# A change to a kernel

A Trainium2 kernel in raw Bass. Each change is traced through the code before it is run; then its result is given, and at the end why.

## The inputs

From the reference program:

~~~python
kernel_name = 'mk_recurrent_d2_jaxref_r4_5af280'
~~~

The reference program's inputs, by name, type and shape:

~~~text
L0_attn_x: float32 [2, 2048, 256]
L0_attn_W_Q: float32 [256, 256]
L0_attn_W_K: float32 [256, 256]
L0_attn_W_V: float32 [256, 256]
L0_attn_W_o: float32 [256, 256]
L0_ffn_centroids: float32 [8, 256]
L0_ffn_ln_g: float32 [8, 256]
L0_ffn_ln_b: float32 [8, 256]
L0_ffn_w1: float32 [8, 1024, 256]
L0_ffn_b1: float32 [8, 1024]
L0_ffn_w2: float32 [8, 256, 1024]
L0_ffn_b2: float32 [8, 256]
L1_attn_Wqkv: float32 [256, 768]
L1_attn_bqkv: float32 [768]
L1_attn_Wproj: float32 [256, 256]
L1_attn_bproj: float32 [256]
L1_ffn_norm_weight: float32 [256]
L1_ffn_gate_weight: bfloat16 [8, 256]
L1_ffn_gate_bias: bfloat16 [8]
L1_ffn_mlp1_weight: bfloat16 [8, 512, 256]
L1_ffn_mlp1_bias: bfloat16 [8, 512]
L1_ffn_mlp2_weight: bfloat16 [8, 256, 256]
L1_ffn_mlp2_bias: bfloat16 [8, 256]
~~~

## The kernel

This version passes the check below. Parts that the changes do not touch are left out, as marked.

~~~python
from contextlib import ExitStack
import numpy as np
import concourse.bass as bass
from concourse import mybir
F32 = mybir.dt.float32
BF16 = mybir.dt.bfloat16
I32 = mybir.dt.int32
U32 = mybir.dt.uint32
ALU = mybir.AluOpType
ACT = mybir.ActivationFunctionType
AX = mybir.AxisListType
P = 128
D = 256
KD = D // P
H = 16
DH = D // H
HG = 4
NG = H // HG
GW = HG * DH
S = 2048
NB = 2
TS = S // P
NT = NB * TS
NU = NG * NB
# ... lines 25 to 30 left out
CH = 512
CT = CH // P
NC = S // CH
# ... lines 34 to 55 left out
class Core:
    def __init__(self, nc, stack):
        self.nc, self.stack, self.held = nc, stack, []
    def sb(self, name, shape, dt=F32, stack=None):
        return (stack or self.stack).enter_context(self.nc.sbuf_tensor(name, shape, dt))
    def ps(self, name, cols, dt=F32, stack=None):
        return (stack or self.stack).enter_context(self.nc.psum_tensor(name, [P, cols], dt))
    def sem(self, name):
        return self.stack.enter_context(self.nc.semaphore(name))
    def phase_sem(self, name):
        self.held.append(self.nc.alloc_semaphore(name))
# ... lines 67 to 73 left out
def bc(ap, axis, n):
    ap = ap.unsqueeze(axis)
    shape = list(ap.shape)
    shape[axis] = n
    return ap.to_broadcast(shape)
def load_constants(core, T):
    nc = core.nc
    T.cst = core.sb("cst", [P, C_COLS])
    T.idb = core.sb("idb", [P, P], BF16)
    T.half_id = core.sb("half_id", [P, 2, P], BF16)
    T.half_mask = core.sb("half_mask", [P, 2, P], BF16)
    T.zero = core.sb("zero", [P, D])
    T.idf = T.cst[:, C_ID:C_ID + P]
# ... lines 87 to 114 left out
def norm_project(core, T, L, x_dram, w_dram, X):
# ... lines 116 to 121 left out
    with ExitStack() as st:
        sb = lambda n, s, d=F32: core.sb(f"a{L}_{n}", s, d, st)
        ps = lambda n, c, d=F32: core.ps(f"a{L}_{n}", c, d, st)
        sem = lambda n: core.phase_sem(f"a{L}_{n}")
# ... lines 126 to 136 left out
        psT = [ps(f"psT{k}", CH) for k in range(KD)]
        NQ = 4
        NV = 2 if L else 1
        psQ = [ps(f"psQ{i}", CH) for i in range(NQ)]
        psV = [ps(f"psV{i}", CH) for i in range(NV)]
# ... lines 142 to 163 left out
        if L:
# ... lines 165 to 171 left out
            turned = sem("turned")
# ... lines 173 to 175 left out
        else:
            cent = sb("cent", [P, KD, NE])
            psC = ps("psC", CH)
            scored = sem("scored")
# ... lines 180 to 184 left out
        with nc.Block() as block:
            @block.sync
            def _(sp):
# ... lines 188 to 202 left out
                def store_parts(c, blk):
                    n = NBLK * c + blk
                    sp.wait_ge(low, n + 1)
                    dst = T.qk_dram[batch(c)][blk // KD][
                        :, blk % KD * P:blk % KD * P + P, token(c):token(c) + CH]
                    if L:
                        dst = T.qk_dram[batch(c)][blk // KD][:, :, token(c):token(c) + CH]\
# ... lines 210 to 238 left out
            def _(dve):
# ... lines 240 to 263 left out
                def turn(c, blk):
                    n = NBLK * c + blk
                    tok = slice(token(c), token(c) + CH)
                    dve.wait_ge(projected, n // 2 + 1)
                    if n >= NR:
                        dve.wait_ge(low, n - NR + 1)
                    other = n ^ 1
                    dve.scalar_tensor_tensor(rest_[n % NR][:, :], psQ[n % NQ][:, :], bqk[:, blk:blk + 1],
                                             cosT[:, tok], ALU.add, ALU.mult)
                    dve.scalar_tensor_tensor(t2_[n % NR][:, :], psQ[other % NQ][:, :], bqk[:, blk ^ 1:(blk ^ 1) + 1],
                                             sinT[:, tok], ALU.add, ALU.mult).then_inc(turned, 1)
# ... lines 275 to 285 left out
                def leave_v(c, half):
# ... lines 287 to 290 left out
                    dst = vs[n % 2][:, :, :, :].rearrange("p g t c -> p t g c")
                    src = psV[n % NV][:, :].rearrange("p (t g c) -> p t g c", t=2, g=NG)
# ... lines 293 to 477 left out
def scores_of_layer1(core, T):
    nc = core.nc
    G = 4
    NGR = NT // G
    with ExitStack() as st:
        sb = lambda n, s, d=F32: core.sb(f"r_{n}", s, d, st)
        ps = lambda n, c, d=F32: core.ps(f"r_{n}", c, d, st)
        sem = lambda n: core.phase_sem(f"r_{n}")
# ... lines 486 to 493 left out
        psT = [ps(f"psT{u}", G * D, BF16) for u in range(2)]
# ... lines 495 to 501 left out
        copied = sem("copied")
        scored = sem("scored")
        left = sem("left")
        with nc.Block() as block:
# ... lines 506 to 511 left out
            def _(dve):
                dve.sem_inc(left, 2)
                dve.tensor_scalar(ms[:, :], T.ss[:, :], 1.0 / D, EPS, ALU.mult, ALU.add).then_inc(mean_ok, 1)
                dve.wait_ge(std_ok, 1)
                dve.reciprocal(rstd[:, :], std[:, :]).then_inc(rstd_ok, 1)
                dve.wait_ge(rstd_ok, 1)
                dve.wait_ge(tab_in, 48)
                for g in range(NGR + 2):
                    for t in range(G * g, G * g + G) if g < NGR else ():
                        dve.scalar_tensor_tensor(T.nf[:, t, :], T.nf[:, t, :], rstd[:, t:t + 1], nw[:, :],
                                                 ALU.mult, ALU.mult).then_inc(normed, 1)
                    if g >= 2:
                        dve.wait_ge(scored, g + 1)
                        dve.tensor_tensor(lg[:, G * (g - 2):G * (g - 1), :],
                                          psL[g % 2][:, 0:G * NE].rearrange("p (t e) -> p t e", e=NE),
                                          bc(gb[:, :], 1, G), ALU.add).then_inc(left, 1)
                dve.wait_ge(left, NGR + 2)
                dve.tensor_copy(T.aff[:, :, :], lg[:, :, :])
            @block.scalar
            def _(act):
                act.sem_inc(copied, 2)
                act.wait_ge(mean_ok, 1)
                act.activation(std[:, :], ms[:, :], ACT.Sqrt).then_inc(std_ok, 1)
                for g in range(NGR):
                    act.wait_ge(transposed, g + 1)
                    act.wait_ge(scored, g + 1)
                    act.copy(nT[g % 2][:, :], psT[g % 2][:, :]).then_inc(copied, 1)
            @block.tensor
            def _(pe):
                pe.sem_inc(scored, 2)
                pe.wait_ge(tab_in, 48)
                for g in range(NGR + 1):
                    if g < NGR:
                        pe.wait_ge(normed, G * g + G)
                        pe.wait_ge(copied, g + 1)
# ... lines 547 to 552 left out
                    if g:
                        pe.wait_ge(copied, g + 2)
                        pe.wait_ge(left, g)
# ... lines 556 to 560 left out
                        m.then_inc(scored, 1)
        core.end_phase()
def route(core, T, L):
    nc = core.nc
    NCH = L + 1
    NV = NCH * NT
    NS = (SLOT1 if L else SLOT0) + 2
    with ExitStack() as st:
        sb = lambda n, s, d=F32: core.sb(f"t{L}_{n}", s, d, st)
        ps = lambda n, c, d=F32: core.ps(f"t{L}_{n}", c, d, st)
        sem = lambda n: core.phase_sem(f"t{L}_{n}")
# ... lines 572 to 588 left out
        psS = ps("psS", 512)
        step = sem("step")
# ... lines 591 to 595 left out
        slot = T.cst[:, C_SLOT:C_SLOT + NS]
        pick = T.cst[:, C_PICK:C_PICK + NE]
        with nc.Block() as block:
            @block.vector
            def _(dve):
                done = [0]
                def then(ins):
                    done[0] += 1
                    ins.then_inc(step, 1)
                    dve.wait_ge(step, done[0])
# ... lines 606 to 619 left out
                src, sh, k = tot, 1, 0
                while sh < NV:
                    dst = run[k % 2]
                    dve.tensor_copy(dst[:, 0:sh, :], src[:, 0:sh, :])
                    then(dve.tensor_tensor(dst[:, sh:NV, :], src[:, sh:NV, :], src[:, 0:NV - sh, :], ALU.add))
                    src, sh, k = dst, 2 * sh, k + 1
# ... lines 626 to 631 left out
                while sh < NE:
                    dst = cum[j % 2]
# ... lines 634 to 676 left out
def load_expert_weights(T, eng, experts):
    for e in experts:
        eng.dma_start(T.w1[:, e, :, :], T.w1_dram[e].rearrange("(k p) f -> p k f", p=P)).then_inc(T.w_in[e], 16)
        eng.dma_start(T.w2[:, e, :, :], T.w2_dram[e].rearrange("(k p) d -> p k d", p=P)).then_inc(T.w_in[e], 16)
def experts0(core, T):
    nc = core.nc
    with ExitStack() as st:
        sb = lambda n, s, d=F32: core.sb(f"e0_{n}", s, d, st)
        ps = lambda n, c, d=F32: core.ps(f"e0_{n}", c, d, st)
        sem = lambda n: core.phase_sem(f"e0_{n}")
# ... lines 687 to 695 left out
        psT = ps("psT", 512)
# ... lines 697 to 717 left out
        with nc.Block() as block:
# ... lines 719 to 792 left out
            def _(pe):
# ... lines 794 to 813 left out
                def body(s, u, loads):
                    pe.wait_ge(h_ready, s + 2)
                    pe.wait_ge(hT_ready, s + 1)
                    for f in range(FC):
                        t = pe.transpose(psG[:, f * P:f * P + P], h[:, f * P:f * P + P], T.idf)
                    t.then_inc(h_turned, 1)
                    if isinstance(s, int) and s + 1 < NE:
                        pe.wait_ge(T.w_in[s + 1], 32)
                    layer1(1 - u, s + 1)
                    turn_x(u, s + 2, loads)
                    e = pe.value_load(T.eid[0:1, bass.ds(s, 1)], min_val=0, max_val=NE - 1)
                    pe.wait_ge(hT_ready, s + 2)
                    pe.wait_ge(y_ready, s + 1)
                    for f in range(FC):
                        m = pe.matmul(psY[:, 0:D], hT[:, f * P:f * P + P],
                                      w2f[:, bass.ds(e * (FC * D) + f * D, D)],
                                      start=(f == 0), stop=(f == FC - 1))
                    m.then_inc(result, 1)
# ... lines 832 to 841 left out
def experts1(core, T):
    nc = core.nc
    with ExitStack() as st:
        sb = lambda n, s, d=F32: core.sb(f"e1_{n}", s, d, st)
        ps = lambda n, c, d=F32: core.ps(f"e1_{n}", c, d, st)
        sem = lambda n: core.phase_sem(f"e1_{n}")
# ... lines 848 to 883 left out
        step = sem("step")
# ... lines 885 to 896 left out
        def over_pairs(eng, lo, hi, body):
            with eng.Fori(0, (hi - lo) // 2) as q:
                for v in range(2):
                    body(2 * q + (lo + v), (lo + v) % 2)
        def uses(n, u):
            return 8 * (n - u)
        with nc.Block() as block:
# ... lines 904 to 931 left out
            def _(dve):
                dve.sem_inc(clipped, 1)
                pair = psP[:, :].rearrange("p (s f) -> p s f", s=2)
                def activate(n, u):
                    def then(ins, k):
                        ins.then_inc(step, 1)
                        dve.wait_ge(step, 3 * n + k)
# ... lines 939 to 952 left out
            def _(act):
# ... lines 954 to 965 left out
                def second(n, u):
                    act.wait_ge(rest_ready, n + 1)
                    act.copy(parts[u][:, 1], r2[u][:, :, :]).then_inc(part2, 1)
# ... lines 969 to 973 left out
                def copy_y(n, u):
                    act.wait_ge(result, n + 2)
                    act.wait_ge(y_out[u], uses(n, u) + 16)
                    act.copy(y[u][:, :, :].rearrange("p s d -> p (s d)"), psY[u][:, :]).then_inc(y_ready, 1)
# ... lines 978 to 988 left out
                def body(n, u):
                    copy_x(n + 2, u)
                    sigmoid(n + 1)
                    copy_y(n - 1, 1 - u)
                    copy_a(n)
                    second(n + 1, 1 - u)
                    store_y(n - 1, 1 - u)
# ... lines 996 to 1002 left out
            def _(pe):
# ... lines 1004 to 1041 left out
                def layer2(n, u):
# ... lines 1043 to 1045 left out
                    for s, e in enumerate(es):
                        dst = psY[u][:, s * D:s * D + D]
# ... lines 1048 to 1060 left out
                def body(n, u):
                    layer1(n + 1, 1 - u)
                    turn_x(n + 2, u)
                    layer2(n - 1, 1 - u)
                    turn_a(n, u)
# ... lines 1066 to 1071 left out
def combine(core, T, L, O, x_dram, w_dram, out_dram):
    nc = core.nc
    NPAIR = NT // 2
    with ExitStack() as st:
        sb = lambda n, s, d=F32: core.sb(f"c{L}_{n}", s, d, st)
        ps = lambda n, c, d=F32: core.ps(f"c{L}_{n}", c, d, st)
        sem = lambda n: core.phase_sem(f"c{L}_{n}")
        two = lambda n, d=F32: [sb(f"{n}{v}", [P, 2, D], d) for v in range(2)]
        w = sb("w", [P, KD, D])
        bias = sb("bias", [P, D])
        RY = 4
        x = [sb(f"x{v}", [P, 2, D]) for v in range(RY)]
        xn = [sb(f"xn{v}", [P, 2, D]) for v in range(RY)]
        ya = [sb(f"ya{v}", [P, 2, D]) for v in range(RY)]
        yb = [sb(f"yb{v}", [P, 2, D]) for v in range(RY)]
        va2, vb2 = two("va"), two("vb")
# ... lines 1088 to 1100 stand in the diff
        y_in = [sem(f"y_in{v}") for v in range(RY)]
        alpha_ok = sem("alpha_ok")
# ... lines 1103 to 1111 stand in the diff
        added = sem("added")
        out = [sem(f"out{v}") for v in range(2)]
# ... lines 1114 to 1123 stand in the diff
            def _(sp):
                sp.dma_start(w[:, :, :], w_dram.rearrange("(k p) n -> p k n", p=P)).then_inc(w_in, 16)
                if L:
# ... lines 1127 to 1129 left out
                def load(p, w4):
                    sp.wait_ge(added, p + 1)
                    sp.dma_start(x[w4][:, :, :], pair(x_dram, p)).then_inc(x_in[w4], 16)
                    sp.wait_ge(mixed, p + 1)
                    sp.dma_start(xn[w4][:, :, :], pair(T.xn_dram, p)).then_inc(x_in[w4], 16)
                def body(p, w4, left):
                    v = w4 % 2
                    sp.wait_ge(added, p + RY + 1)
                    sp.dma_start(pair(out_dram, p), r[v][:, :, :]).then_inc(out[v], 16)
                    if left >= RY:
                        load(p + RY, w4)
# ... lines 1141 to 1143 left out
                for v in range(2):
                    sp.wait_ge(out[v], 16 * (NPAIR // 2 + 1))
            @block.gpsimd
            def _(pool):
                for t in range(NT):
                    p, u = t // 2, t % 2
                    pool.wait_ge(mixed, p + 1)
                    for c in range(L + 1):
                        k = c * NT + t
                        pool.indirect_dma_start(
                            out=(yb if c else ya)[p % RY][:, u, :], out_offset=None, in_=T.result_dram[L],
                            in_offset=bass.IndirectOffsetOnAxis(ap=T.pos[:, k:k + 1], axis=0))\
                            .then_inc(y_in[p % RY], 16)
            @block.vector
            def _(dve):
                dve.sem_inc(mixed, RY)
                dve.sem_inc(biased, 2)
                dve.sem_inc(added, RY)
                NSTEP = 3 if L else 2
                def mix(p, w4):
                    v = w4 % 2
                    va, vb, hb = va2[v], vb2[v], hb2[v]
                    def then(ins, k):
                        ins.then_inc(step, 1)
                        if k:
                            dve.wait_ge(step, NSTEP * p + k)
                    dve.wait_ge(x_in[w4], 32 // RY * (p - w4) + 32)
                    dve.wait_ge(y_in[w4], (L + 1) * (32 // RY * (p - w4) + 32))
# ... lines 1172 to 1194 left out
                def finish(p, w4):
                    v = w4 % 2
                    dve.wait_ge(product, p + 3)
                    dve.wait_ge(gated, p + 3)
                    scores = psS[v][:, :].rearrange("p (t d) -> p t d", t=2)
                    if L:
                        dve.tensor_tensor(s0[v][:, :, :], scores, bc(bias[:, :], 1, 2), ALU.add).then_inc(biased, 1)
# ... lines 1202 to 1205 left out
                    else:
                        dve.tensor_tensor(s1[v][:, :, :], scores, g[v][:, :, :], ALU.mult).then_inc(biased, 1)
                        dve.wait_ge(biased, p + 3)
                    dve.wait_ge(out[v], uses(p, v) + 16)
                    dve.tensor_tensor(r[v][:, :, :], s1[v][:, :, :], x[w4][:, :, :], ALU.add).then_inc(added, 1)
                def body(p, w4, left):
                    v = w4 % 2
                    if left >= 1:
                        mix(p + 1, (w4 + 1) % RY)
                    finish(p, w4)
                if L == 0:
                    dve.wait_ge(alpha_ok, 1)
                    dve.tensor_scalar(be[:, :], al[:, :], -1.0, 1.0, ALU.mult, ALU.add).then_inc(alpha_ok, 1)
                    dve.wait_ge(alpha_ok, 2)
                else:
                    dve.wait_ge(w_in, 32)
                mix(0, 0)
# ... lines 1223 to 1281 stand in the diff
PAIRS = HG // 2
NPB = 16
AHEAD_AT = HG * 75
AHEAD_FROM = HG * 60
LAG = 2
ORDER = '0m odd 0n odd 1m odd 2m 1n 2n 3m even 3n even V even'.split()
PIECES = [(c, i4, 2 * p + a, kc) for c in range(NC) for i4 in range(CT) for p in range(PAIRS)
          for kc in range(c + 1) for a in range(2)]
NPIECE = len(PIECES)
NGROUP = sum(CT * (c + 1) for c in range(NC))
def piece_tiles(c, i4, h, kc):
# ... lines 1293 to 1305 left out
def attention_plan(kind):
    if kind == "first":
        return maxima_steps(1, 0, chunk_end(1)) + [("lift", 1, 0), ("lift", 1, 1)]
    groups = [(c, j) for c in range(NC) for j in range(CT * (c + 1))]
    width = [HG * min(CT, CT * (c + 1) - j) for c, j in groups]
    at = [sum(width[:n]) for n in range(NGROUP + 1)]
# ... lines 1312 to 1314 left out
    def spread(which, first_piece, end_piece, lo, hi):
        pairs = [PIECES[n] for n in range(first_piece, end_piece, 2)]
        total, gone = sum(piece_tiles(*p) for p in pairs), 0
        for k, (c, i4, h, kc) in enumerate(pairs):
# ... lines 1319 to 1321 left out
            for side in range(2):
                beside[side][slot].append(("max", which, c, i4, h + side, kc))
            if first_piece + 2 * k + 2 == chunk_end(c):
                negates[slot].append(("negate", which, c))
                lifts[min(slot + 2, NGROUP - 1)].append(("lift", which, c))
            gone += w
    if kind == "head":
        spread(0, chunk_end(1), chunk_end(2), 0, HG * 22)
        spread(0, chunk_end(2), NPIECE, HG * 22, AHEAD_FROM)
    else:
        spread(0, AHEAD, NPIECE, 0, AHEAD_FROM)
# ... lines 1333 to 1339 stand in the diff
            value = ("value", 0) + groups[n - LAG]
        else:
            value = None if kind == "head" else ("value", -1) + groups[n - LAG]
        for token in ORDER:
            if token in ("even", "odd"):
# ... lines 1345 to 1347 left out
                plan += beside[side][n][done[side]:upto]
                done[side] = upto
            elif token == "V":
# ... lines 1351 to 1361 stand in the diff
        if value and value[3] == CT * (value[2] + 1) - 1:
# ... lines 1363 to 1369 stand in the diff
        self.steps, self.score_slot = [], {}
        ns = nm = 0
        for s in attention_plan(kind):
            if s[0] == "open":
                self.score_slot[s[1:]] = ns
            slot = self.score_slot[s[1:]] if s[0] in ("open", "close") else \
# ... lines 1376 to 1382 stand in the diff
    def fills_s(self, slot):
        return self.scores - self.last_s if slot == self.last_s else 1
    def fills_m(self, slot):
        return self.maxima - self.last_m if slot == self.last_m else 1
def attention(core, T, L, O):
    nc = core.nc
    first, head, body, tail = (Plan(k) for k in ("first", "head", "body", "tail"))
    plan_of = lambda m: head if m == 0 else tail if m == NU - 1 else body
    before_s = lambda m: first.scores + (head.scores + (m - 1) * body.scores if m else 0)
    before_m = lambda m: first.maxima + (head.maxima + (m - 1) * body.maxima if m else 0)
    with ExitStack() as st:
        sb = lambda n, s, d=F32: core.sb(f"s{L}_{n}", s, d, st)
        ps = lambda n, c, d=F32: core.ps(f"s{L}_{n}", c, d, st)
        sem = lambda n: core.phase_sem(f"s{L}_{n}")
        raw = [sb(f"raw{u}", [P, TS, GW]) for u in range(2)]
        va = [sb(f"va{u}", [P, TS, HG, 32]) for u in range(2)]
        if L:
            qX, kX, qY, kY = ([sb(f"{n}{u}", [P, PAIRS, S], BF16) for u in range(2)] for n in ("qX", "kX", "qY", "kY"))
            pr = sb("pr", [P, NPB, CH])
# ... lines 1402 to 1404 left out
            qX, kX, qY, kY = ([in_w2(NE // 2 * u + i) for u in range(2)] for i in range(4))
            pr = T.w1[:, NE // 2:NE, :, :].rearrange("p e k f -> p (e k f)").rearrange("p (n c) -> p n c", n=NPB)
        piece = [sb(f"piece{i}", [P, CT, HG, NC]) for i in range(2)]
# ... lines 1408 to 1416 stand in the diff
        loaded = [sem(f"loaded{u}") for u in range(2)]
        stack_in = [sem(f"stack_in{u}") for u in range(2)]
        pad_ok = sem("pad_ok")
        staged = sem("staged")
# ... lines 1421 to 1426 left out
        scored = sem("scored")
        exped = sem("exped")
        valued = sem("valued")
# ... lines 1430 to 1439 stand in the diff
        YROWS = len(MINOR) * DH
        SMALL = (slice(0, YROWS + MR), slice(64, 64 + YROWS + MR))
        MAXROW = (YROWS, 64 + YROWS)
        STACK = 16 * 2 * 2 * NPART
        LIFT = 16 * HG
        def every_unit(emit):
            emit(first, -1, 0, 0)
            for m in range(NU):
# ... lines 1448 to 1450 left out
        with nc.Block() as block:
            @block.sync
            def _(sp):
                def load_unit(m):
                    u = m % 2
                    sp.wait_ge(staged, m + 1)
                    sp.dma_start(raw[u][:, :, :], T.v_dram[m]).then_inc(loaded[u], 16)
                    if m >= 2:
                        sp.wait_ge(valued, NGROUP * (m - 1) + 4)
                    for which, big, small in ((0, qX, qY), (1, kX, kY)):
                        src = T.qk_dram[m % NB][which]
                        for dst, table in ((big, MAIN), (small, MINOR)):
                            for i, parts in enumerate(table):
                                for a in range(2):
# ... lines 1465 to 1472 stand in the diff
                        m = n + which
                        sp.wait_ge(exped, base + slot + plan.fills_s(slot) + RS)
                        for h in range(HG):
                            a, row = h % 2, h % 2 * HG + h // 2 * MR
                            sp.dma_start(qY[m % 2][MAXROW[a]:MAXROW[a] + MR, h // 2, c * CH:c * CH + CH],
# ... lines 1478 to 1482 left out
                lift(first, -1, 0)
                for m in range(NU):
                    if 1 <= m < NU - 1:
                        load_unit(m + 1)
# ... lines 1487 to 1492 stand in the diff
                pads = [0]
                def pad(ins):
                    pads[0] += 1
                    ins.then_inc(pad_ok, 1)
                    pool.wait_ge(pad_ok, pads[0])
# ... lines 1498 to 1505 stand in the diff
                    u = m % 2
                    pool.wait_ge(loaded[u], 16 * (m // 2) + 16)
                    if m >= 2:
                        pool.wait_ge(valued, NGROUP * (m - 1) + 4)
                    pool.tensor_copy(va[u][:, :, :, 0:DH], raw[u][:, :, :].rearrange("p t (h d) -> p t h d", h=HG))\
                        .then_inc(staged, 1)
                def emit(plan, n, base_s, base_m):
                    for step, slot in plan.steps:
                        kind, which = step[0], step[1]
                        m = n + which if kind not in ("open", "close") else n
                        if kind == "close":
# ... lines 1517 to 1521 left out
                            pool.wait_ge(exped, base_s + slot + plan.fills_s(slot) + RS)
# ... lines 1523 to 1534 left out
                            if L == 0 and (m, j) == (NU - 1, CT - 1):
                                pool.wait_ge(scattered, 16 * NT)
                                pool.wait_ge(valued, NGROUP * (NU - 1) + 4)
                                load_expert_weights(T, pool, range(NE // 2))
                        elif kind == "negate":
                            _, _, c = step
                            g = NC * m + c
                            pool.wait_ge(row_max, g + 1)
                            nm_ = nm[c % 2][:, :, :].rearrange("p t (b a) -> p t a b", a=2)
                            pool.tensor_copy(nmp[c % 2][:, :, :, :, 0], nm_).then_inc(rounded, 1)
                            pool.wait_ge(rounded, g + 1)
                            pool.tensor_tensor(nmp[c % 2][:, :, :, :, 1], nm_, nmp[c % 2][:, :, :, :, 0], ALU.subtract)\
                                .then_inc(max_split, 1)
# ... lines 1548 to 1558 stand in the diff
                every_unit(emit)
                pool.wait_ge(scattered, 16 * (L + 1) * NT)
# ... lines 1561 to 1567 stand in the diff
                        m = n + which if kind not in ("open", "close") else n
                        par = m % 2
                        if kind == "max":
                            _, _, c, i4, h, kc = step
                            if (c, i4, kc) == (0, 0, 0) and h < 2:
# ... lines 1573 to 1575 left out
                            i = CT * c + i4
                            w = P * piece_tiles(c, i4, h, kc)
# ... lines 1578 to 1584 left out
                            x.then_inc(rowscores, plan.fills_m(slot))
                        elif kind == "lift":
                            _, _, c = step
                            pe.wait_ge(max_split, NC * m + c + 1)
                            pe.wait_ge(exped, base_s + slot + 1)
                            dst = psS[slot % RS][:, :].bitcast(BF16)
# ... lines 1591 to 1593 left out
                            x.then_inc(scored, plan.fills_s(slot))
                        elif kind in ("open", "close"):
                            _, c, j, h = step
                            opens = kind == "open"
                            if opens:
                                if j == 0 and h == 0:
                                    pe.wait_ge(lift_in[c % 2], LIFT * (NC // 2 * n + c // 2 + 2))
                                pe.wait_ge(exped, base_s + slot + 1)
# ... lines 1602 to 1606 left out
                            if not opens:
                                x.then_inc(scored, plan.fills_s(slot))
                        elif kind == "value":
                            _, _, c, j = step
                            g = group_number(c, j)
                            if j >= CT * c:
                                pe.wait_ge(cut, TS * m + j + 1)
                            else:
                                last = plan.score_slot[c, j, HG - 1]
                                pe.wait_ge(exped, base_s + last + plan.fills_s(last) + RS)
                            if j == 0:
                                pe.wait_ge(taken, NC * m + c + 1)
                                if c == 0:
                                    pe.wait_ge(staged, m + 3)
                            a = first_col(c, j)
                            for h in range(HG):
                                x = pe.matmul(psV[32 * h:32 * h + 32, a:CH], va[par][:, j, h, :],
# ... lines 1624 to 1637 stand in the diff
                act.sem_inc(exped, RS)
                act.sem_inc(taken, 1)
                def emit(plan, n, base_s, base_m):
                    for step, slot in plan.steps:
                        kind, which = step[0], step[1]
                        m = n + which
                        if kind == "lift":
                            _, _, c = step
                            act.wait_ge(scored, base_s + slot + 1)
# ... lines 1647 to 1664 stand in the diff
                            a = first_col(c, j)
                            act.wait_ge(scored, base_s + slot + 1)
                            if h == 0:
                                act.wait_ge(valued, NGROUP * n + g + 1)
                            act.activation(pr[:, (HG * g + h) % NPB, a:CH], psS[slot % RS][:, a:CH],
                                           ACT.Exp, scale=float(DH) ** -0.5).then_inc(exped, plan.fills_s(slot))
                every_unit(emit)
            @block.vector
            def _(dve):
                dve.sem_inc(reduced, RM)
                def emit(plan, n, base_s, base_m):
                    for step, slot in plan.steps:
                        kind, which = step[0], step[1]
                        m = n + which
                        if kind == "max":
                            _, _, c, i4, h, kc = step
                            dve.wait_ge(rowscores, base_m + slot + 1)
                            w = P * piece_tiles(c, i4, h, kc)
                            dve.tensor_reduce(piece[c % 2][:, i4, h, kc:kc + 1], psM[slot % RM][:, 0:w], AX.X, ALU.max,
                                              negate=True).then_inc(reduced, plan.fills_m(slot))
                        elif kind == "negate":
                            _, _, c = step
                            last = slot - 1
                            dve.wait_ge(reduced, base_m + last + plan.fills_m(last) + RM)
                            dve.tensor_reduce(nm[c % 2][:, :, :], piece[c % 2][:, :, :, 0:c + 1], AX.X, ALU.min)\
# ... lines 1690 to 1698 stand in the diff
    with ExitStack() as stack:
        core = Core(nc, stack)
        class T:
            pass
        T.cst_dram, T.cos_dram, T.sin_dram = ins["cst"], ins["cos"], ins["sin"]
        T.cent_dram, T.w1_dram, T.w2_dram = ins["cent"], ins["w1"], ins["w2"]
        T.gb0_dram, T.b1_dram, T.b2_dram = ins["gb0"], ins["b1"], ins["b2"]
        T.bqk_dram, T.bv_dram = ins["bqk"], ins["bv"]
        T.bproj_dram = ins["bproj"]
        T.nw_dram, T.gw_dram, T.gb_dram = ins["nw"], ins["gw"], ins["gb"]
        T.m1_dram, T.m2_dram, T.mb1_dram, T.mb2_dram = ins["m1"], ins["m2"], ins["mb1"], ins["mb2"]
        T.qk_dram = [[core.dram(f"qk{b}{i}", [3, D, S], BF16) for i in range(2)] for b in range(NB)]
        T.v_dram = core.dram("v", [NU, P, TS, GW])
        T.xn_dram = core.dram("xn", [NT * P, D])
        x1_dram = core.dram("x1", [NT * P, D])
        T.sorted_dram = [core.dram("sorted0", [(SLOT0 + 2) * P, D]), core.dram("sorted1", [(SLOT1 + 2) * P, D], BF16)]
        T.result_dram = [core.dram("result0", [SLOT0 * P, D]), core.dram("result1", [SLOT1 * P, D])]
        load_constants(core, T)
        T.w_in = [core.sem(f"w_in{e}") for e in range(NE)]
        T.cleared = [core.sem("cleared0"), core.sem("cleared1")]
        T.aff = core.sb("aff", [P, NT, NE])
        T.pos = core.sb("pos", [P, 2 * NT], U32)
# ... lines 1721 to 1727 stand in the diff
                T.X = T.w1[:, 0:NE // 2, :, :].rearrange("p e k f -> p (e k f)").rearrange("p (t d) -> p t d", d=D)
                norm_project(core, T, 0, ins["x"], ins["wqkv0"], T.X)
                route(core, T, 0)
                attention(core, T, 0, O)
                experts0(core, T)
            combine(core, T, 0, O, ins["x"], ins["wo0"], x1_dram)
        with ExitStack() as st:
            T.nf = core.sb("nf", [P, NT, D], BF16, st)
            T.ss = core.sb("ss", [P, NT], F32, st)
            with ExitStack() as sx:
                T.X = core.sb("X1", [P, NT, D], F32, sx)
# ... lines 1739 to 1745 stand in the diff
def kernel(**inputs):
    import numpy as _np
    import concourse.bacc as _bacc
# ... lines 1749 to 1751 left out
    def halves(m):
        return m.reshape(m.shape[:-1] + (2, H, DH // 2, 2)).swapaxes(-1, -2).swapaxes(-2, -3).reshape(m.shape)
# ... lines 1754 to 1785 left out
    for name, v in arrays.items():
        v = _np.ascontiguousarray(v)
        feed["in_" + name] = v
        ins[name] = nc.dram_tensor("in_" + name, v.shape, _mybir.dt.from_np(v.dtype), kind="ExternalInput").ap()
# ... lines 1790 to 1793 left out
~~~

## The check

Each version is built for the chip and then run in the instruction-level simulator with its race detector on. The run must end, and the outputs must be finite and agree with the reference within bounds. A version can fail by a data race, a semaphore race, a deadlock, NaN or inf, wrong values, a read of memory that it has not written, or a refusal by the build. The simulator fills memory that was never written with NaN and refuses most reads of bytes that still belong to an earlier tile.

## Change 1, to the kernel above

~~~diff
--- before.py
+++ after.py
@@ -1088,13 +1088,11 @@
         hb2 = [sb(f"hb{v}", [P, 2, 2, D], BF16) for v in range(2)]
         fo = two("fo", BF16 if L else F32)
         g = two("g")
-        os_, oT = two("os"), two("oT")
         s0, s1 = two("s0"), two("s1")
         r = two("r")
         al = sb("al", [P, NT])
         be = sb("be", [P, NT])
         warm = sb("warm", [P, 1])
-        psT = [ps(f"psT{v}", 512) for v in range(2)]
         psS = [ps(f"psS{v}", 512) for v in range(2)]
         w_in = sem("w_in")
         x_in = [sem(f"x_in{v}") for v in range(RY)]
@@ -1103,9 +1101,6 @@
         step = sem("step")
         mixed = sem("mixed")
         gated = sem("gated")
-        staged = sem("staged")
-        turned = sem("turned")
-        oT_ready = sem("oT_ready")
         product = sem("product")
         biased = sem("biased")
         multiplied = sem("multiplied")
@@ -1114,10 +1109,7 @@
         pair = lambda ap, p: ap.rearrange("(t p) d -> p t d", p=P)[:, bass.ds(2 * p, 2), :]
         uses = lambda p, v: 8 * (p - v)
         def over_pairs(eng, body):
-            with eng.Fori(0, NPAIR // RY - 1) as j:
-                for v in range(RY):
-                    body(RY * j + v, v, RY)
-            for p in range(NPAIR - RY, NPAIR):
+            for p in range(NPAIR):
                 body(p, p % RY, NPAIR - 1 - p)
         with nc.Block() as block:
             @block.sync
@@ -1223,59 +1215,27 @@
                 over_pairs(dve, body)
             @block.scalar
             def _(act):
-                act.sem_inc(oT_ready, 2)
                 act.sem_inc(gated, 2)
                 if L == 0:
                     act.activation(al[:, :], T.top[:, 0, :], ACT.Sigmoid).then_inc(alpha_ok, 1)
                 act.activation(warm[:, :], T.cst[:, C_ONE:C_ONE + 1], ACT.Silu)
-                def stage(p, v):
-                    act.wait_ge(turned, p + 1)
-                    src = O[:, :, :, :].rearrange("p g t c -> p g (t c)")[:, :, bass.ds(p * (2 * GW), 2 * GW)]
-                    act.activation(os_[v][:, :, :].rearrange("p t (g c) -> p g t c", g=NG),
-                                   src.rearrange("p g (t c) -> p g t c", t=2), ACT.Copy).then_inc(staged, 1)
-                def ahead(p, v):
-                    act.wait_ge(turned, p + 3)
-                    act.wait_ge(product, p + 1)
-                    act.copy(oT[v][:, :, :].rearrange("p t d -> p (t d)"), psT[v][:, :]).then_inc(oT_ready, 1)
+                for p in range(NPAIR):
+                    v = p % 2
                     act.wait_ge(mixed, p + RY + 1)
                     act.wait_ge(added, p + RY - 1)
                     act.activation(g[v][:, :, :], fo[v][:, :, :], ACT.Silu).then_inc(gated, 1)
-                def body(p, w4, left):
-                    v = w4 % 2
-                    if left >= 2:
-                        stage(p + 2, v)
-                    if left >= 1:
-                        ahead(p + 1, 1 - v)
-                stage(0, 0)
-                stage(1, 1)
-                ahead(0, 0)
-                over_pairs(act, body)
             @block.tensor
             def _(pe):
-                pe.sem_inc(turned, 2)
                 pe.sem_inc(product, 2)
                 pe.wait_ge(w_in, 32 if L else 16)
-                def turn(p, v):
-                    pe.wait_ge(staged, p + 1)
-                    pe.wait_ge(oT_ready, p + 1)
-                    for t in range(2):
-                        for k in range(KD):
-                            c = (t * KD + k) * P
-                            m = pe.transpose(psT[v][:, c:c + P], os_[v][:, t, k * P:k * P + P], T.idf)
-                    m.then_inc(turned, 1)
-                def body(p, w4, left):
-                    v = w4 % 2
-                    if left >= 1:
-                        turn(p + 1, 1 - v)
-                    pe.wait_ge(oT_ready, p + 3)
+                for p in range(NPAIR):
+                    v = p % 2
                     pe.wait_ge(biased, p + 1)
                     for t in range(2):
                         for k in range(KD):
-                            m = pe.matmul(psS[v][:, t * D:t * D + D], oT[v][:, t, k * P:k * P + P], w[:, k, :],
-                                          start=(k == 0), stop=(k == KD - 1))
+                            m = pe.matmul(psS[v][:, t * D:t * D + D], O[:, k, (2 * p + t) * P:(2 * p + t + 1) * P],
+                                          w[:, k, :], start=(k == 0), stop=(k == KD - 1))
                     m.then_inc(product, 1)
-                turn(0, 0)
-                over_pairs(pe, body)
         core.end_phase()
 RS = 4
 RM = 3
@@ -1333,7 +1293,6 @@
     if kind != "tail":
         spread(1, 0, AHEAD, AHEAD_FROM, HG * 134)
     plan = []
-    inverts = []
     for n, (c, j) in enumerate(groups):
         done, place = [0, 0], [0, 0]
         if n >= LAG:
@@ -1351,11 +1310,8 @@
                 if value:
                     plan.append(value)
                 plan += lifts[n]
-                plan += inverts
-                inverts = []
-                if j == LAG and (c or kind != "head"):
-                    plan.append(("finish", 0, c - 1) if c else ("finish", -1, NC - 1))
-                    inverts = [("invert",) + plan[-1][1:]]
+                if j == LAG + 1 and (c or kind != "head"):
+                    plan.append(("invert", 0, c - 1) if c else ("invert", -1, NC - 1))
             else:
                 plan.append(("open" if token[1] == "m" else "close", c, j, int(token[0])))
         plan += negates[n]
@@ -1363,7 +1319,7 @@
             plan.append(("take",) + value[1:3])
     if kind == "tail":
         c = NC - 1
-        plan += [("value", 0) + g for g in groups[NGROUP - LAG:]] + [("take", 0, c), ("finish", 0, c), ("invert", 0, c)]
+        plan += [("value", 0) + g for g in groups[NGROUP - LAG:]] + [("take", 0, c), ("invert", 0, c)]
     return plan
 class Plan:
     def __init__(self, kind):
@@ -1376,7 +1332,7 @@
                 nm if s[0] in ("max", "negate") else ns
             self.steps.append((s, slot))
             ns += s[0] == "open"
-            ns += s[0] in ("lift", "finish")
+            ns += s[0] == "lift"
             nm += s[0] == "max"
         self.last_s, self.last_m = ns - 1, nm - 1
         self.scores, self.maxima = -(-ns // RS) * RS, -(-nm // RM) * RM
@@ -1408,9 +1364,9 @@
         nm = [sb(f"nm{i}", [P, CT, HG]) for i in range(2)]
         nmp = [sb(f"nmp{i}", [P, CT, 2, PAIRS, MR], BF16) for i in range(2)]
         rows = [sb(f"rows{u}", [HG * MR, CH], BF16) for u in range(2)]
-        osb = sb("osb", [P, CH])
-        rcp = [sb(f"rcp{i}", [P, CT, HG]) for i in range(2)]
-        turned = [sb(f"turned{i}", [P, CH]) for i in range(2)]
+        osb = [sb(f"osb{i}", [P, CH]) for i in range(2)]
+        total = [sb(f"total{i}", [P, CH]) for i in range(2)]
+        rcp = [sb(f"rcp{i}", [P, CH]) for i in range(2)]
         psM = [ps(f"psM{i}", CH) for i in range(RM)]
         psS = [ps(f"psS{i}", CH) for i in range(RS)]
         psV = ps("psV", CH)
@@ -1430,10 +1386,12 @@
         taken = sem("taken")
         rcp_ok = sem("rcp_ok")
         written = sem("written")
-        copied = sem("copied")
+        o_in = [sem(f"o_in{i}") for i in range(2)]
         scattered = sem("scattered")
         cut = sem("cut")
-        O2 = O[:, :, :, :].rearrange("p n t c -> p (n t c)")
+        OUT = 16 * 2 * HG
+        half_of = lambda m: slice(m // NB % 2 * GW, m // NB % 2 * GW + GW)
+        out_cols = lambda m, c: slice(m % NB * S + c * CH, m % NB * S + c * CH + CH)
         MAIN = ((0, 0), (0, 1), (1, 0), (1, 1))
         MINOR = ((0, 2), (2, 0))
         SIDE = (slice(0, 64), slice(64, P))
@@ -1465,8 +1423,21 @@
                                     r = 64 * a + i * DH
                                     heads = src[parts[which], m // NB * GW:m // NB * GW + GW, :]                                        .rearrange("(b a d) t -> a d b t", a=2, d=DH)[a]
                                     sp.dma_start(dst[u][r:r + DH, :, :], heads).then_inc(stack_in[u], 16)
+                def bring_out(m, c):
+                    g = NC * m + c
+                    sp.wait_ge(taken, g + 2)
+                    if g >= 2:
+                        sp.wait_ge(rcp_ok, g - 1)
+                    for h in range(HG):
+                        r = m // NB % 2 * GW + h * DH
+                        sp.dma_start(total[c % 2][r:r + DH, :], osb[c % 2][32 * h + DH:32 * h + 32, :])\
+                            .then_inc(o_in[c % 2], 16)
+                        sp.dma_start(O[r:r + DH, m // NB // 2, out_cols(m, c)], osb[c % 2][32 * h:32 * h + DH, :])\
+                            .then_inc(o_in[c % 2], 16)
                 def lift(plan, n, base):
                     for step, slot in plan.steps:
+                        if step[0] == "take":
+                            bring_out(n + step[1], step[2])
                         if step[0] != "lift":
                             continue
                         _, which, c = step
@@ -1487,6 +1458,7 @@
                     lift(plan_of(m), m, before_s(m))
                 for i in range(2):
                     sp.wait_ge(lift_in[i], LIFT * (NU * NC // 2 + 1))
+                    sp.wait_ge(o_in[i], OUT * (NU * NC // 2))
             @block.gpsimd
             def _(pool):
                 pool.sem_inc(staged, 2)
@@ -1498,8 +1470,7 @@
                 for u in range(2):
                     for a in range(2):
                         pad(pool.memset(kY[u][MAXROW[a]:MAXROW[a] + MR, :, :], 1.0))
-                    pad(pool.memset(va[u][:, :, :, DH:32], 0.0))
-                    pad(pool.memset(va[u][:, :, :, DH:DH + 1], 1.0))
+                    pad(pool.memset(va[u][:, :, :, DH:32], 1.0))
                 fill = pool.to_reg(0.0)
                 todo = list(range((L + 1) * NT))
                 def stage(m):
@@ -1548,11 +1519,8 @@
                         elif kind == "invert":
                             _, _, c = step
                             pool.wait_ge(rcp_ok, NC * m + c + 1)
-                            view = turned[c % 2][:, :].rearrange("p (t h w) -> p t h w", t=CT, h=HG)
-                            dst = O2[:, m * (TS * GW) + c * CT * GW:m * (TS * GW) + (c + 1) * CT * GW]\
-                                .rearrange("p (t h d) -> p t h d", t=CT, h=HG)
-                            pool.tensor_tensor(dst, view[:, :, :, 0:DH], bc(rcp[c % 2][:, :, :], 3, DH), ALU.mult)\
-                                .then_inc(written, 1)
+                            dst = O[half_of(m), m // NB // 2, out_cols(m, c)]
+                            pool.tensor_tensor(dst, dst, rcp[c % 2][half_of(m), :], ALU.mult).then_inc(written, 1)
                 stage(0)
                 stage(1)
                 pool.wait_ge(T.cleared[L], 16 if L else 16 * NE)
@@ -1561,7 +1529,7 @@
             @block.tensor
             def _(pe):
                 pe.sem_inc(valued, 4)
-                pe.wait_ge(pad_ok, 8)
+                pe.wait_ge(pad_ok, 6)
                 def emit(plan, n, base_s, base_m):
                     for step, slot in plan.steps:
                         kind, which = step[0], step[1]
@@ -1624,14 +1592,6 @@
                                               pr[:, (HG * g + h) % NPB, a:CH],
                                               start=(j == 0), stop=(j == CT * c + CT - 1))
                             x.then_inc(valued, 1)
-                        elif kind == "finish":
-                            _, _, c = step
-                            pe.wait_ge(taken, NC * m + c + 2)
-                            pe.wait_ge(exped, base_s + slot + 1)
-                            for i4 in range(CT):
-                                x = pe.transpose(psS[slot % RS][:, i4 * P:i4 * P + P], osb[:, i4 * P:i4 * P + P],
-                                                 T.idf)
-                            x.then_inc(scored, plan.fills_s(slot))
                 every_unit(emit)
             @block.scalar
             def _(act):
@@ -1647,18 +1607,12 @@
                             act.wait_ge(lift_in[c % 2], LIFT * (NC // 2 * m + c // 2 + 1))
                             act.copy(rows[c % 2][:, :], psS[slot % RS][:, :].bitcast(BF16)[0:HG * MR, 0:CH])\
                                 .then_inc(exped, plan.fills_s(slot))
-                        elif kind == "finish":
-                            _, _, c = step
-                            act.wait_ge(scored, base_s + slot + 1)
-                            if NC * m + c >= 2:
-                                act.wait_ge(written, NC * m + c - 1)
-                            act.copy(turned[c % 2][:, :], psS[slot % RS][:, :]).then_inc(exped, plan.fills_s(slot))
-                            act.wait_ge(exped, base_s + slot + plan.fills_s(slot) + RS)
-                            act.sem_inc(copied, 1)
                         elif kind == "take":
                             _, _, c = step
                             act.wait_ge(valued, NGROUP * m + group_number(c, CT * (c + 1)) + 4)
-                            act.copy(osb[:, :], psV[:, :]).then_inc(taken, 1)
+                            if NC * m + c >= 2:
+                                act.wait_ge(o_in[c % 2], OUT * ((NC * m + c) // 2))
+                            act.copy(osb[c % 2][:, :], psV[:, :]).then_inc(taken, 1)
                         elif kind == "close":
                             _, c, j, h = step
                             g = group_number(c, j)
@@ -1690,9 +1644,10 @@
                                 .then_inc(row_max, 1)
                         elif kind == "invert":
                             _, _, c = step
-                            dve.wait_ge(copied, NC * m + c + 1)
-                            view = turned[c % 2][:, :].rearrange("p (t h w) -> p t h w", t=CT, h=HG)
-                            dve.reciprocal(rcp[c % 2][:, :, :], view[:, :, :, DH]).then_inc(rcp_ok, 1)
+                            dve.wait_ge(o_in[c % 2], OUT * ((NC * m + c) // 2 + 1))
+                            if NC * m + c >= 2:
+                                dve.wait_ge(written, NC * m + c - 1)
+                            dve.reciprocal(rcp[c % 2][half_of(m), :], total[c % 2][half_of(m), :]).then_inc(rcp_ok, 1)
                 every_unit(emit)
         core.end_phase()
 def build(nc, ins, out):
@@ -1721,7 +1676,7 @@
         T.eid = core.sb("eid", [P, SLOT1 + 2], I32)
         T.top = core.sb("top", [P, 2, NT])
         with ExitStack() as st:
-            O = core.sb("O0", [P, NG, NT, GW], F32, st)
+            O = core.sb("O0", [P, KD, NT * P], F32, st)
             with ExitStack() as sw:
                 T.w1 = core.sb("w1", [P, NE, KD, F0], F32, sw)
                 T.w2 = core.sb("w2", [P, NE, F0 // P, D], F32, sw)
@@ -1739,7 +1694,7 @@
                 norm_project(core, T, 1, x1_dram, ins["wqkv1"], T.X)
             scores_of_layer1(core, T)
             route(core, T, 1)
-            O = core.sb("O1", [P, NG, NT, GW], F32, st)
+            O = core.sb("O1", [P, KD, NT * P], F32, st)
             attention(core, T, 1, O)
             experts1(core, T)
             combine(core, T, 1, O, x1_dram, ins["wo1"], out)
~~~

### Trace

1. Hunks in order.
 - Combine: `os_, oT`, `psT` and the semaphores `staged`, `turned`, `oT_ready` go. `over_pairs` is unrolled.
 - Combine ACT keeps only the Silu in its loop over pairs. Combine PE reads `O[:, k, ...]` as the stationary operand.
 - Plan: `finish` goes. `invert` sits at `j == LAG + 1`, and score slots are counted without `finish`.
 - Attention buffers: `osb` x2, `total` x2, `rcp` [P, CH] x2. Semaphores: `o_in` x2 added, `copied` removed.
 - SP gains `bring_out` at each `take`, plus final waits. The pad becomes one memset per u, and PE waits `pad_ok` 6.
 - Pool `invert` multiplies inside O. PE and ACT `finish` go. ACT `take` waits `o_in`. DVE `invert` reads `total`.
 - O becomes [P, KD, NT*P].

2. Combine loop. NPAIR = 16, RY = 4. SP `body` loads when `left >= RY`: p=0 has left 15 and loads pair 4; p=11 has left 4 and loads pair 15; p=12 has left 3 and loads none. `w4 = p % 4` is the earlier index. Waits such as `32 // RY * (p - w4) + 32` become plain integers: 32, then 64 at p=4. DVE calls `mix(p+1)` while left >= 1, so up to mix(15).

3. Removed waits in combine ACT. Does the Silu still have all it needs? It keeps `mixed, p + RY + 1` (mix(p) done, initial 4) and `added, p + RY - 1` (finish(p-2) done, so `g[v]` is free). At p=0 these are 5 and 3; at p=15, 20 and 18. `fo[v]` is rewritten by mix(p+2), which follows finish(p) on DVE, and that waits `gated, p + 3`. With initial 2 this means Silu p is complete. Closed.

4. Combine PE. At p=0, `biased, 1` against initial 2 passes; at p=2 it wants 3, which is finish(0) having read `psS[0]`. `product` starts at 2 and DVE waits p+3. `O` was written in an earlier block, and `w` is covered by the `w_in` wait. The operands are fp32 SBUF, 128 x 128 stationary and 128 x 256 moving, with output columns t*256..t*256+255 of one 2 KiB bank. The start at t=1 clears written-bits for the bank, but the t=0 sum is finished by then and its data stays.

5. Are features and tokens in the right place? `w` has row k*128+p on partition p. For unit m, group m//NB = g4, head h: `r = g4 % 2 * 64 + 16h`, k = g4//2, so k*128 + r = 64*g4 + 16h. That is the column order `NG, GW` had before. Middle case m=5: g4=2, r=0..63, k=1, batch 1, columns 2048 + 512c. Combine reads `(2p+t)*P`, which is batch*2048 + token. The values agree, and all 8 units x 4 chunks x 64 rows cover O's 128 x 2 x 4096.

6. Pads. Per u there are two `kY` memsets and one `va`, times two = 6, matching `pad_ok, 6` (formerly 2*(2+2) = 8). Columns 16..31 of each head are now all ones, so psV rows 32h+16..32h+31 all hold the exponent sum. `total[r:r+16]` takes `osb[32h+16:32h+32]`, giving every feature row its own head's sum. psV is fully written, four heads of 32 rows, with j=0 spanning all columns from `first_col`.

7. `o_in` counts. Each chunk issues 4 heads x 2 DMAs x 16 = 128 = OUT. Let G = 4m+c, parity c%2.
 - G=0: ACT take raises `taken` to 2; SP waits G+2 = 2; DVE waits 128.
 - G=2: ACT waits `o_in[0]` >= 128 (G=0 landed), SP waits `taken` 4 and `rcp_ok` 1, DVE waits 256 and `written` 1.
 - G=17: ACT waits 128*8, SP `rcp_ok` 16 (invert 15), DVE 128*9 and `written` 16.
 - G=31: ACT 128*15, SP `taken` 33 and `rcp_ok` 30, DVE 128*16. The final wait is 128*16.

 Question: can DMAs of G+2 fill the threshold of G, as the Trainium skill's DMA page warns for two transfers sharing a semaphore? No. ACT's take of G+2 first waits for the full count of G, and SP issues only after that take. SP also waits `rcp_ok >= G+1`, which follows DVE's wait. No mix of increments can meet the wait early.

8. Buffer reuse. `osb[c%2]` is overwritten after its eight DMAs completed (ACT wait). `total[c%2]` is overwritten after the reciprocal of G-2. `rcp[c%2]` is overwritten after pool multiply G-2 (`written >= G-1`). Pool reads O after `rcp_ok >= G+1`, which follows DVE's wait on the complete `o_in`, so the DMA data has landed. The two DMAs' destinations are disjoint, and the other half's rows belong to another unit.

9. Deadlock. All engines walk one plan. `take` of chunk c comes at group (c+1, 1), and `invert` at (c+1, 3), which exists even for c+1 = 0 with 4 groups. Every new wait points at an earlier plan step or at another engine's part of the same one: take G uses bring_out G-2, bring_out G uses take G and invert G-2, invert G uses bring_out G and invert G-2. SP has one forward wait: `load_unit(m+1)` before plan m waits `valued` through unit m-1, whose last values are at n=0,1 of plan m. The bring_out of (m-1, 3) follows value n=1, so these values do not need it. Take (m-1, 3) needs only bring_out (m-1, 1), issued in plan m-1. No cycle appears.

10. Score slots. Without `finish` the last slot in tail is a close. Closes run in slot order 0..3 and lifts come at V after `3n`, so the increments of `scored` and `exped` stay in slot order. Plan totals round up to RS = 4; with 4k+1 slots the last adds 4, and the next plan's slot 0 needs 4k+1 increments, which that jump gives. Consistent.

11. Legality. Pool `tensor_tensor` has both inputs and the output on the same 64 partitions, SBUF fp32, no PSUM. DVE reciprocal starts at partition 0 or 64. The DMAs move SBUF to SBUF with partitions in dim 0. `m` is a Python integer in `every_unit`.

12. Space, layer 0 attention. `pr` and `X` views give w1 = 65,536 B; the `qX` views (8 KiB each, 8 of them) give w2 = 65,536; O 32,768; raw 8,192; va 16,384; piece 512; nm 128; nmp 128 if MR is 2; rows 2,048; osb, total, rcp 4,096 each = 12,288. Sum 203,520. Printed globals: idb 256, half_id and half_mask 1,024, zero 1,024, aff 1,024, pos 256, top 256, eid about 300: about 207,660 in all. Against about 212,800, about 5,100 B remain for `cst`, or some 1,280 columns. `C_COLS` is left out; its named parts (identity, slot, pick, one) need a few hundred. The total cannot be closed, but no overflow is shown. PSUM is 3+4+1 = 8 banks, unchanged.

13. Weighing. Nothing traced fails. The riskiest new access is the DMA-written `total` and O read by DVE and Pool, closed by `dve.wait_ge(o_in[c % 2], OUT * ((NC * m + c) // 2 + 1))` together with ACT's `o_in` wait. SBUF space is the residual doubt. The forecast is a pass.

Verdict before the run: it passes the check (chance of passing: 86 in 100).

### Result

The version failed with a data race.

~~~text
RaceCondition: Serialization hazard (Pool instruction with Q7 core 4 reading SBUF partitions 64-79 then Pool instruction with Q7 core 0 reading SBUF partitions 64-79): the earlier instruction completes at semaphore $133 >= 512 and engine Pool has only waited for $133 >= 0 when the current instruction issues; two Q7 cores both reading, or both writing, the same 16 SBUF partitions at the same time can corrupt data and hang the Pool engine (seen on trn2 hardware). Make the Pool engine wait for the earlier instruction's completion before it issues the current one.
Earlier instruction:
I-2399 :  PL DMACopy out=[dt.float32@sorted0_set:[[256, 5376], [1, 256]]] in=[dt.float32@w1_set+7936:[[16384, 128], [1, 256]], dt.uint32@pos_set+31:[[64, 128], [1, 1]], R[Pool_last_index_2397]] queue=qPoolDynamic mode=Copy oob_is_err=True cce_op=AluOpType.bypass single_packet=False ant_dge_precooked=False  update:S[s0_scattered]+=16
Current instruction:
I-2506 :  PL TensorTensor wait:S[s0_rcp_ok]>=9 out=[dt.float32@O0_set+524288:[[8192, 64], [1, 512]]] in=[dt.float32@O0_set+524288:[[8192, 64], [1, 512]], dt.float32@s0_rcp0_set+32768:[[512, 64], [1, 512]]] op=AluOpType.mult  update:S[s0_written]++1
~~~

## Trying a fix

The message names two Pool instructions. I-2399 is a `sorted0` scatter with its `pos` offsets on 128 partitions, and by the message core 4 reads partitions 64-79 for it. I-2506 is the new multiply: `rcp_ok >= 9` gives G=8, unit m=2, whose `half_of(m)` starts at partition 64. Q7 cores count from that start, so its core 0 reads partitions 64-79 too. Pool has waited only for `scattered >= 0`, not 512, so nothing separates them. The line `dst = O[half_of(m), ...]` set this off; the old multiply began at partition 0. Units 2, 3, 6 and 7 share the slip. A repair needs no unfenced Pool compute from partition 64. Waiting for each scatter would couple independent work; DVE has the `rcp` operand already and no Q7 cores, so the multiply belongs there, behind a wait on its reciprocal.

~~~diff
--- before.py
+++ after.py
@@ -1517,9 +1517,4 @@
                             pool.tensor_tensor(nmp[c % 2][:, :, :, :, 1], nm_, nmp[c % 2][:, :, :, :, 0], ALU.subtract)\
                                 .then_inc(max_split, 1)
-                        elif kind == "invert":
-                            _, _, c = step
-                            pool.wait_ge(rcp_ok, NC * m + c + 1)
-                            dst = O[half_of(m), m // NB // 2, out_cols(m, c)]
-                            pool.tensor_tensor(dst, dst, rcp[c % 2][half_of(m), :], ALU.mult).then_inc(written, 1)
                 stage(0)
                 stage(1)
@@ -1649,4 +1644,7 @@
                                 dve.wait_ge(written, NC * m + c - 1)
                             dve.reciprocal(rcp[c % 2][half_of(m), :], total[c % 2][half_of(m), :]).then_inc(rcp_ok, 1)
+                            dve.wait_ge(rcp_ok, NC * m + c + 1)
+                            dst = O[half_of(m), m // NB // 2, out_cols(m, c)]
+                            dve.tensor_tensor(dst, dst, rcp[c % 2][half_of(m), :], ALU.mult).then_inc(written, 1)
                 every_unit(emit)
         core.end_phase()
~~~

Pool keeps no multiply on partitions 64-127, so the named pair is gone for all units and both layers. On DVE both inputs start in one quadrant, `rcp_ok` orders the read after the reciprocal, and the `o_in` wait covers O. Counts of `rcp_ok` and `written` stay the same, no buffer is added, and DVE gains no forward wait. The remaining risk is a left-out line that relied on Pool's wait, or a second fault that this stop hid. Chance of passing: 84 in 100.

The patched version passed the check.

The run confirms that the multiply on DVE, behind its wait on `rcp_ok`, passes the check; the patched version was not run on a chip. The patch cures the fault: no Q7 core takes part in the multiply any more. It gives up Pool's share of the inversion: each multiply now stands in DVE's queue, ahead of the reductions that follow it there. The printed Pool memsets that start at `MAXROW[a]` already have the waits of `pad`.

## Why change 1 failed

Pool's Q7 cores are counted from an operand's start partition, and two cores both reading, or both writing, the same 16 partitions at once are a hazard. The message bears out the counting, in that it names core 0 for an operand that starts at partition 64. It states the hazard and reports corruption and hangs on trn2 hardware; a chip would be at risk. The Trainium skill's GPSIMD Engine Reference supports the base: consecutive Pool instructions are no barrier between cores. Before the change the multiply covered all 128 partitions from 0, so each core had the same partitions as in the scatter.

The trace in hindsight. Step 11 went wrong. It passed the Pool `tensor_tensor` because both inputs and the output share "the same 64 partitions". That tests the operands against each other and never against the preceding Pool instructions. Steps 7 and 8 followed only cross-engine waits. Step 11 even noted the start "0 or 64", though for the DVE reciprocal, and drew nothing from it for Pool.

The printed code pointed to the danger. `half_of` does not always start at partition 0. The scatter call itself is in left-out lines, but Pool's `pool.wait_ge(scattered, 16 * (L + 1) * NT)` hinted at work tracked by `scattered`, and the printed waits on that semaphore come only at the last unit and after `every_unit(emit)`. The `pad` helper waits after each memset, including those starting at `MAXROW[a]`.

Step 13 named O and `total` as the riskiest accesses, but weighed only the arrival of their data. The `o_in` thresholds of step 7 hold, and the patched version relies on them.

To carry over. When a change gives a Pool compute instruction a start partition other than that of the Pool work before or after it, map Q7 cores from each operand's start.
